# A change to a kernel

A Trainium2 kernel in raw Bass. Each change is traced through the code before it is run; then its result is given, and at the end why.

## The inputs

The reference program's inputs, by name, type and shape:

~~~text
L0_attn_x: float32 [8, 512, 256]
L0_attn_w_disp: float32 [256, 256]
L0_attn_b_disp: float32 [256]
L0_attn_w_val: float32 [256, 256]
L0_attn_b_val: float32 [256]
L0_attn_rel_pos_emb: float32 [32, 16]
L0_attn_w_state: float32 [16, 16]
L0_attn_b_state: float32 [16]
L0_attn_w_strain: float32 [16, 16]
L0_attn_b_strain: float32 [16]
L0_attn_w_state_i: float32 [16, 16]
L0_attn_w_state_j: float32 [16, 16]
L0_attn_w_pos: float32 [16, 16]
L0_attn_w_bond_out: float32 [16, 1]
L0_attn_b_bond_out: float32 [1]
L0_attn_w_damage: float32 [16, 16]
L0_attn_b_damage: float32 [16]
L0_attn_w_damage_out: float32 [16, 1]
L0_attn_b_damage_out: float32 [1]
L0_attn_w_cproj: float32 [256, 256]
L0_attn_b_cproj: float32 [256]
L0_ffn_gate_w: float32 [256, 64]
L0_ffn_gate_b: float32 [64]
L0_ffn_w1: float32 [64, 256, 1024]
L0_ffn_b1: float32 [64, 1024]
L0_ffn_w2: float32 [64, 1024, 256]
L0_ffn_b2: float32 [64, 256]
L1_attn_Wq: float32 [256, 256]
L1_attn_Wk: float32 [256, 256]
L1_attn_Wv: float32 [256, 256]
L1_attn_Wo: float32 [256, 256]
L1_attn_bo: float32 [256]
L1_attn_rel_emb: float32 [17]
L1_ffn_gate_W: float32 [256, 8]
L1_ffn_W1: float32 [8, 256, 128]
L1_ffn_b1: float32 [8, 128]
L1_ffn_W2: float32 [8, 128, 256]
L1_ffn_b2: float32 [8, 256]
L1_ffn_Ws1: float32 [256, 128]
L1_ffn_bs1: float32 [128]
L1_ffn_Ws2: float32 [128, 256]
L1_ffn_bs2: float32 [256]
L1_ffn_route_scale: float32 []
~~~

## The kernel

This version passes the check below. Parts that the changes do not touch are left out, as marked.

~~~python
from contextlib import ExitStack
import numpy as np
import concourse.bass as bass
from concourse import mybir
FP32 = mybir.dt.float32
BF16 = mybir.dt.bfloat16
U32 = mybir.dt.uint32
ALU = mybir.AluOpType
ACT = mybir.ActivationFunctionType
AX = mybir.AxisListType
P = 128
B, S, D = 8, 512, 256
TPB = S // P
DC = D // P
# ... lines 15 to 36 left out
def load_phase(core, x_dram, scratch):
    nc = core.nc
    with ExitStack() as ctx:
        x_in = core.semaphore("x_in")
        zeroed = core.semaphore("zeroed")
        spare_zeroed = core.semaphore("spare_zeroed")
        block = ctx.enter_context(nc.Block())
        @block.sync
        def _(sp):
            sp.dma_start(core.x[:, TPB:(B + 1) * TPB, :],
                         x_dram.rearrange("b (j p) d -> p (b j) d", p=P)).then_inc(x_in, 16)
            sp.wait_ge(spare_zeroed, 1)
            per = TPB
            for rows in scratch:
                view = rows.rearrange("(n p r) d -> n p r d", p=P, r=per)
                for m in range(rows.shape[0] // (P * per)):
                    sp.dma_start(view[m], core.x[:, (B + 1) * TPB:, :]).then_inc(core.cleared, 16)
                    core.clears += 1
            sp.wait_ge(x_in, 16)
        @block.gpsimd
        def _(pool):
            nc.gpsimd.memset(core.x[:, (B + 1) * TPB:, :], 0.0).then_inc(spare_zeroed, 1)
            nc.gpsimd.memset(core.x[:, 0:TPB, :], 0.0)
            nc.gpsimd.memset(core.ident[:, :], 0.0).then_inc(zeroed, 1)
            pool.wait_ge(zeroed, 1)
            nc.gpsimd.affine_select(out=core.ident[:, :], in_=core.ident[:, :], compare_op=ALU.not_equal,
                                    fill=1.0, base=0, pattern=[[-1, P]], channel_multiplier=1)
# ... lines 64 to 73 left out
class Norm:
    def __init__(self, core, ctx, name, xn_buffers=1, pad=0):
        nc = core.nc
        self.core, self.nc = core, nc
        sb = lambda n, s: ctx.enter_context(nc.sbuf_tensor(f"{name}_{n}", s, FP32))
        sem = lambda n: core.semaphore(f"{name}_{n}")
# ... lines 80 to 86 left out
        self.xn_t = [sb(f"xn_t{k}", [P, DC, pad + S]) for k in range(2)]
# ... lines 88 to 94 left out
    def dve_stats(self, i):
# ... lines 96 to 102 left out
        nc.vector.tensor_scalar(self.var_eps[:, :], self.mean_var[:, :, 1], EPS, None,
                                ALU.add).then_inc(self.var_ready, 1)
# ... lines 105 to 127 left out
    def dve_copy_t(self, i, k, guard=True, chunks=range(DC)):
# ... lines 129 to 132 left out
        for c in chunks:
            nc.vector.wait_ge(self.t_ready, i * DC + c + 1)
            nc.vector.tensor_copy(self.xn_t[k][:, c, self.pad:], self.tp[:, :]).then_inc(self.t_copied, 1)
    def wait_xn_t(self, eng, i):
        eng.wait_ge(self.t_copied, (i + 1) * DC)
def ffn1_phase(core, name, gate_w, w1, b1, w2, b2, ws1, bs1, ws2, bs2, route_scale):
# ... lines 139 to 144 left out
    with ctx:
        sb = lambda n, s, dt=FP32: ctx.enter_context(nc.sbuf_tensor(f"{name}_{n}", s, dt))
        ps = lambda n, s: ctx.enter_context(nc.psum_tensor(f"{name}_{n}", s, FP32))
        sem = lambda n: core.semaphore(f"{name}_{n}")
# ... lines 149 to 185 left out
        def _(sp):
            def load(dst, src, **kind):
                sp.dma_start(dst, src, **kind).then_inc(loaded, 16)
# ... lines 189 to 299 left out
        def _(dve):
            def gates(i, k):
# ... lines 302 to 324 left out
                nc.vector.tensor_tensor(gate[k][:, :, 0:E], part[0][:, :, :], part[1][:, :, :],
                                        ALU.add).then_inc(gate_ready, 1)
# ... lines 327 to 329 left out
            def add(i, k, n):
# ... lines 331 to 372 left out
def attn1_phase(core, name, parts_dram, wq, wk, wv, wo, bo, rel_emb):
    nc = core.nc
    NH = 16
# ... lines 376 to 388 left out
    TB = 2
# ... lines 390 to 393 left out
    with ctx:
        sb = lambda n, s, dt=FP32: ctx.enter_context(nc.sbuf_tensor(f"{name}_{n}", s, dt))
        ps = lambda n, s: ctx.enter_context(nc.psum_tensor(f"{name}_{n}", s, FP32))
        sem = lambda n: core.semaphore(f"{name}_{n}")
# ... lines 398 to 423 left out
        t_ps = [ps(f"t_ps{k}", [P, S]) for k in range(TB)]
# ... lines 425 to 453 left out
        out_ready = sem("out_ready")
# ... lines 455 to 510 left out
        def _(pe):
# ... lines 512 to 560 left out
            def values(i, k, m):
                t, h = divmod(m, NH)
                group, g = divmod(h, HG)
                wait_copied(i, m)
                if h == 0:
                    pe.wait_ge(o_copied, i * TPB + t + 1)
                for kb in range(t + 1):
                    last = nc.tensor.matmul(o_ps[g * VC:(g + 1) * VC, group * P:(group + 1) * P],
                                            v_sb[k][:, kb, h, :], prob_t[:, m % TR, kb * P:(kb + 1) * P],
                                            start=kb == 0, stop=kb == t)
                last.then_inc(pv_done, 1)
# ... lines 572 to 584 left out
            def output(n):
# ... lines 586 to 589 left out
                nc.tensor.matmul(misc[:, D:2 * D], ones[:, :], bo_sb[:, :], start=False,
                                 stop=True).then_inc(out_ready, 1)
# ... lines 592 to 641 left out
        def _(act):
            def empty(i, m):
# ... lines 644 to 646 left out
                nc.scalar.copy(prob_t[:, m % TR, 0:(t + 1) * P],
                               t_ps[m % TB][:, 0:(t + 1) * P]).then_inc(t_act, 1)
# ... lines 649 to 679 left out
        def _(dve):
# ... lines 681 to 709 left out
            def empty(i, m):
# ... lines 711 to 713 left out
                nc.vector.tensor_copy(prob_t[:, m % TR, 0:(t + 1) * P],
                                      t_ps[m % TB][:, 0:(t + 1) * P]).then_inc(t_dve, 1)
# ... lines 716 to 718 left out
            def divide(n):
# ... lines 720 to 723 left out
                nc.vector.tensor_tensor(ctx_sb[:, :].rearrange("p (h d) -> p h d", d=HD), o[:, :, 0:HD],
                                        inv[:, :, :].broadcast_to([P, NH, HD]), ALU.mult).then_inc(ctx_ready, 1)
# ... lines 726 to 728 left out
            def add_out(n, xt):
                dve.wait_ge(out_ready, n + 1)
                nc.vector.tensor_tensor(xt, misc[:, D:2 * D], xt, ALU.add).then_inc(out_added, 1)
# ... lines 732 to 795 left out
CAP = 128
class Sparse:
    def __init__(self, core, ctx, experts):
        nc = core.nc
        self.rows_in = nc.dram_tensor("rows_in", (experts * CAP, D), FP32, kind="Internal").ap()
        self.rows_out = nc.dram_tensor("rows_out", (experts * CAP, D), FP32, kind="Internal").ap()
def ffn0_phase(core, sparse, name, gate_w, gate_b, w1, b1, w2, b2):
# ... lines 803 to 805 left out
    R = 4
    NT = B * TPB
    NK = TPB * TOP
    ctx = ExitStack()
    with ctx:
        sb = lambda n, s, dt=FP32: ctx.enter_context(nc.sbuf_tensor(f"{name}_{n}", s, dt))
        sem = lambda n: core.semaphore(f"{name}_{n}")
# ... lines 813 to 819 left out
        def load_weights(sp, s, e):
            sp.dma_start(w1_sb[s][:, :, :], w1[e, :, :].rearrange("(c p) h -> p c h", p=P)).then_inc(w_loaded[s], 16)
            sp.dma_start(w2_sb[s][:, :, :], w2[e, :, :].rearrange("(c p) d -> p c d", p=P)).then_inc(w_loaded[s], 16)
            sp.dma_start(b2_sb[s][:, :], b2[bass.ds(e, 1), :].rearrange("o d -> (o d)").partition_broadcast(P)).then_inc(w_loaded[s], 16)
# ... lines 824 to 826 left out
def route(core, sparse, name, gate_w, gate_b, E, best, valid, place, load_weights, R):
    nc = core.nc
    NK = TPB * TOP
    NB = 4
    ctx = ExitStack()
    with ctx:
        sb = lambda n, s, dt=FP32: ctx.enter_context(nc.sbuf_tensor(f"{name}_{n}", s, dt))
        ps = lambda n, s: ctx.enter_context(nc.psum_tensor(f"{name}_{n}", s, FP32))
        sem = lambda n: core.semaphore(f"{name}_{n}")
# ... lines 836 to 840 left out
        before = sb("before", [P, P], BF16)
# ... lines 842 to 926 left out
        def _(dve):
# ... lines 928 to 935 left out
            def step(turn, k):
# ... lines 937 to 986 left out
                nc.vector.tensor_tensor(target[k][:, :, :], over[:, :, :], expert[:, :, :], ALU.add).then_inc(target_ready, 1)
# ... lines 988 to 992 left out
def experts(core, sparse, name, b1, E, H, R, w1_sb, w2_sb, b2_sb, w_loaded, load_weights):
# ... lines 994 to 997 left out
    with ctx:
        sb = lambda n, s, dt=FP32: ctx.enter_context(nc.sbuf_tensor(f"{name}_{n}", s, dt))
        ps = lambda n, s: ctx.enter_context(nc.psum_tensor(f"{name}_{n}", s, FP32))
        sem = lambda n: core.semaphore(f"{name}_{n}")
# ... lines 1002 to 1004 left out
        rows = [sb(f"rows{s}", [P, D]) for s in range(R)]
# ... lines 1006 to 1008 left out
        t_ps = ps("t_ps", [P, 512])
# ... lines 1010 to 1026 left out
        def _(sp):
            def load_rows(s, e):
                sp.dma_start(rows[s][:, :], sparse.rows_in[bass.ds(e * CAP, CAP), :]).then_inc(x_loaded[s], 16)
# ... lines 1030 to 1040 left out
        def _(pool):
            with pool.Fori(0, E // 2) as pair:
                for k in range(2):
# ... lines 1044 to 1046 left out
                    pool.dma_start(sparse.rows_out[bass.ds(e * CAP, CAP), :], y_sb[k][:, :]).then_inc(y_stored[k], 16)
# ... lines 1048 to 1117 left out
        def _(dve):
# ... lines 1119 to 1121 left out
            def prepare(e, k):
# ... lines 1123 to 1126 left out
                nc.vector.tensor_copy(rows_t[k][:, :, :],
                                      t_ps[:, 0:D].rearrange("p (c q) -> p c q", q=P)).then_inc(x_copied, 1)
            def finish(e, k, s, stored):
# ... lines 1130 to 1132 left out
                nc.vector.tensor_tensor(y_sb[k][:, :], y_ps[k][:, 0:D], b2_sb[s][:, :], ALU.add).then_inc(y_copied, 1)
# ... lines 1134 to 1147 left out
def combine(core, sparse, name, best, valid, place):
    nc = core.nc
    NK = TPB * TOP
    ctx = ExitStack()
    with ctx:
        sb = lambda n, s, dt=FP32: ctx.enter_context(nc.sbuf_tensor(f"{name}_{n}", s, dt))
        sem = lambda n: core.semaphore(f"{name}_{n}")
        shifted = sb("shifted", [P, B, TOP, TPB])
        total = sb("total", [P, B, 1, TPB])
        index = [sb(f"index{k}", [P, NK], U32) for k in range(2)]
# ... lines 1158 to 1171 left out
        def _(pool):
            with pool.Fori(0, B // 2) as pair:
                for k in range(2):
# ... lines 1175 to 1177 left out
                    for n in range(NK):
                        nc.gpsimd.indirect_dma_start(
                            out=back[k][:, n, :], out_offset=None, in_=sparse.rows_out,
                            in_offset=bass.IndirectOffsetOnAxis(ap=index[k][:, n:n + 1], axis=0),
                            bounds_check=sparse.rows_out.shape[0] - 1, oob_is_err=False).then_inc(gathered[k], 16)
        @block.vector
        def _(dve):
            def fetch(i, k):
                nc.vector.drain()
                nc.vector.tensor_copy(gate[k][:, :], shifted[:, i, :, :].rearrange("p r j -> p (r j)"))
                nc.vector.tensor_copy(index[k][:, :], place[:, i, :, :].rearrange("p r j -> p (r j)")).then_inc(index_ready, 1)
            def use(i, k, count):
                nc.vector.drain()
                dve.wait_ge(gathered[k], count)
                for r in range(TOP):
                    if r:
                        nc.vector.drain()
                    for j in range(TPB):
                        xt = core.tile(i + 1, j)
                        nc.vector.scalar_tensor_tensor(out=xt, in0=back[k][:, r * TPB + j, :],
                                                       scalar=gate[k][:, r * TPB + j:r * TPB + j + 1], in1=xt,
                                                       op0=ALU.mult, op1=ALU.add)
            nc.vector.tensor_tensor(shifted[:, :, :, :], best[:, :, :, :],
                                    best[:, :, 0:1, :].broadcast_to([P, B, TOP, TPB]), ALU.subtract).then_inc(shift_ready, 1)
            dve.wait_ge(exp_ready, 1)
            nc.vector.tensor_tensor(total[:, :, :, :], shifted[:, :, 0:1, :], shifted[:, :, 1:2, :], ALU.add)
            nc.vector.drain()
            nc.vector.tensor_tensor(total[:, :, :, :], total[:, :, :, :], shifted[:, :, 2:3, :], ALU.add)
# ... lines 1206 to 1208 left out
            nc.vector.tensor_tensor(shifted[:, :, :, :], shifted[:, :, :, :],
                                    total[:, :, :, :].broadcast_to([P, B, TOP, TPB]), ALU.mult)
# ... lines 1211 to 1217 left out
            with dve.Fori(0, B // 2 - 1) as pair:
                for k in range(2):
                    i = pair * 2 + k
                    use(i, k, (pair + 1) * (16 * NK))
                    fetch(i + 2, k)
# ... lines 1223 to 1229 stand in the diff
    BD = w_state.shape[0]
    NH = D // BD
    HH = P // BD
    HALF = NH // HH
    PAD = WIN
    DG = 4
    NQ = WIN // DG
    STEPS = HALF * NQ
    PG = P // HH
    GSTEPS = PG // DG
    GROUPS = STEPS // GSTEPS
    QROWS = P // DG
    SPAN = 2 * WIN
    NBLK = S // WIN
# ... lines 1244 to 1250 stand in the diff
    FIN = 4
    FIRST = 13
# ... lines 1253 to 1258 stand in the diff
    with ctx:
# ... lines 1260 to 1272 stand in the diff
        COLS = 5 * BD
        SM = COLS + 5 + WIN
        W_BOND, W_DAMAGE, B_STATE, B_STRAIN, B_DAMAGE, POS = range(COLS, COLS + 6)
        small = sb("small", [BD, SM])
        rel_t = sb("rel_t", [BD, WIN])
        w_pos_sb = sb("w_pos", [BD, BD])
        select = sb("select", [BD, HH, BD])
        small_rep = sb("small_rep", [P, SM])
        diag = sb("diag", [P, HH, BD])
# ... lines 1282 to 1288 stand in the diff
        token_b = sb("token_b", [P, 4, HALF])
        bond_act_b = sb("bond_act_b", [P, HALF])
        win = sb("win", [P, P])
# ... lines 1292 to 1294 left out
        band_before = sb("band_before", [P, WIN])
        col_bond = sb("col_bond", [P, 2 * DG - 1, HH])
        col_damage = sb("col_damage", [P, 2 * DG - 1, HH])
        early = sb("early", [P, WIN])
# ... lines 1299 to 1303 left out
        xn_t = [sb(f"xn_t{k}", [P, DC, PAD + S]) for k in range(NX)]
        xm_t = sb("xm_t", [P, DC, S])
        a_sb = [sb(f"a{h}", [P, PAD + S]) for h in range(HALF)]
# ... lines 1307 to 1312 stand in the diff
        top = sb("top", [P, TPB * NH, 1])
# ... lines 1314 to 1320 stand in the diff
        dmg_ps = ps("dmg_ps", [P, S])
        q_ps = [ps(f"q_ps{h}", [P, S]) for h in range(HALF)]
        tok_ps = ps("tok_ps", [P, S])
        t_ps = ps("t_ps", [P, 512])
# ... lines 1325 to 1331 left out
        pads_ready = sem("pads_ready")
# ... lines 1333 to 1373 left out
        w_copied_act = sem("w_copied_act")
        w_copied_dve = sem("w_copied_dve")
        out_ready = sem("out_ready")
        ctx_ready = sem("ctx_ready")
        ctx_turned = sem("ctx_turned")
        ctx_copied = sem("ctx_copied")
        proj_ready = sem("proj_ready")
# ... lines 1381 to 1386 stand in the diff
            return dg // GSTEPS * PG + dg % GSTEPS
        def places(x, d):
            first = x[:, d + 1:d + 1 + S]
            return bass.AP(tensor=first.tensor, offset=first.offset, ap=[first.ap[0], [GSTEPS, DG], [1, S]])
        def finishing(s, stage):
            x, now = divmod(s - FIRST, FIN)
# ... lines 1393 to 1400 stand in the diff
        def softmax_batch(s, q):
            i, now = divmod(s, STEPS)
            return i - 1 if now == q and i > 0 else None
        @block.sync
        def _(sp):
            def load(dst, src, **kind):
                sp.dma_start(dst, src, **kind).then_inc(loaded, 16)
            sp.dma_start(rel_t[:, :], rel_pos.rearrange("w d -> d w"),
                         allow_slow_non_contiguous=True).then_inc(rel_loaded, 16)
            sp.dma_start(w_pos_sb[:, :], w_pos).then_inc(rel_loaded, 16)
            for n, w in enumerate((w_state, w_state_i, w_state_j, w_strain, w_damage)):
                sp.dma_start(small[:, n * BD:(n + 1) * BD], w).then_inc(rel_loaded, 16)
            sp.dma_start(small[:, W_BOND:W_BOND + 1], w_bond).then_inc(rel_loaded, 16)
            sp.dma_start(small[:, W_DAMAGE:W_DAMAGE + 1], w_damage_out).then_inc(rel_loaded, 16)
            for n, b in enumerate((b_state, b_strain, b_damage)):
                sp.dma_start(small[:, B_STATE + n:B_STATE + n + 1],
                             b.rearrange("(d o) -> d o", o=1)).then_inc(rel_loaded, 16)
            sp.dma_start(w_disp_sb[:, :, :], w_disp.rearrange("(c p) n -> p c n", p=P)).then_inc(disp_loaded, 16)
            load(b_disp_sb[:, :], b_disp.rearrange("(h p) -> p h", p=P), allow_slow_non_contiguous=True)
            load(w_val_sb[:, :, :, :, :].rearrange("p c h r d -> p c (h r d)"), w_val.rearrange("(c p) n -> p c n", p=P))
            load(b_val_sb[:, :, :, :].rearrange("p h r d -> p (h r d)"), b_val.partition_broadcast(P))
# ... lines 1422 to 1425 left out
            def skew_weights(j):
# ... lines 1427 to 1429 left out
                for a in range(BPT):
                    row = TPB * NH * SPAN
                    rows = bass.AP(tensor=skew_dram.tensor, offset=a * WIN * row + 1,
                                   ap=[[row + 1, WIN], [SPAN, TPB * NH], [1, WIN]])
                    sp.dma_start(rows, bond[j % 2][a * WIN:(a + 1) * WIN, :, :, :].rearrange(
                        "p j h w -> p (j h) w")).then_inc(skew_stored, 16)
                if j:
# ... lines 1437 to 1445 stand in the diff
        def _(pool):
            nc.gpsimd.memset(diag[:, :, :], 1.0)
            nc.gpsimd.memset(win[:, :], 1.0)
            nc.gpsimd.memset(band_before[:, :], 1.0 / WIN)
# ... lines 1450 to 1453 left out
            nc.gpsimd.affine_select(out=diag[:, :, :], in_=diag[:, :, :], compare_op=ALU.is_ge, fill=0.0,
                                    base=0, pattern=[[-BD, HH], [0, BD]], channel_multiplier=1)
# ... lines 1456 to 1458 left out
            nc.gpsimd.affine_select(out=diag[:, :, :], in_=diag[:, :, :], compare_op=ALU.is_ge, fill=0.0,
                                    base=BD - 1, pattern=[[BD, HH], [0, BD]], channel_multiplier=-1).then_inc(diag_ready, 1)
            nc.gpsimd.affine_select(out=win[:, :], in_=win[:, :], compare_op=ALU.is_ge, fill=0.0,
                                    base=WIN - 1, pattern=[[-1, P]], channel_multiplier=1)
            nc.gpsimd.affine_select(out=band_before[:, :], in_=band_before[:, :], compare_op=ALU.is_ge, fill=0.0,
                                    base=WIN - 1 - P, pattern=[[-1, WIN]], channel_multiplier=1)
            nc.gpsimd.affine_select(out=early[:, :], in_=early[:, :], compare_op=ALU.is_ge, fill=MASKED,
                                    base=-(WIN - 1), pattern=[[1, WIN]], channel_multiplier=1)
# ... lines 1467 to 1477 left out
            def damage_chunk(n):
                i, q = divmod(n, STEPS)
                h, dg = divmod(q, NQ)
# ... lines 1481 to 1484 left out
                nc.gpsimd.tensor_tensor(dmg_buf[n % RING][:, :, :], places(c_sb[h], first_place(dg)),
                                        c_sb[h][:, PAD:].unsqueeze(1).broadcast_to([P, DG, S]),
                                        ALU.subtract).then_inc(dmg_pre, 1)
            def less_top(j):
                rows = bond[j % 2][:, :, :, :].rearrange("p j h w -> p (j h) w")
                pool.wait_ge(top_ready, j + 1)
                nc.gpsimd.tensor_tensor(rows, rows, top[:, :, :].broadcast_to([P, TPB * NH, WIN]),
                                        ALU.subtract).then_inc(soft_ready, 1)
            normalise(0)
            for k in range(NX):
                nc.gpsimd.memset(xn_t[k][:, :, 0:PAD], 0.0)
            for h in range(HALF):
# ... lines 1497 to 1503 stand in the diff
                i, q = divmod(s, STEPS)
                if s + 1 < CHUNKS:
                    damage_chunk(s + 1)
                j = softmax_batch(s, 3)
                if j is not None:
# ... lines 1509 to 1512 left out
        def _(pe):
            def columns(n, kind):
                i, q = divmod(n, STEPS)
                g, part = divmod(n, GSTEPS)
                if kind == 0:
# ... lines 1518 to 1521 left out
                else:
                    buf, bank, col = dmg_buf, dmg_ps, col_damage
# ... lines 1524 to 1530 left out
                last.then_inc((bond_used, dmg_used)[kind], 1)
# ... lines 1532 to 1535 left out
                                               core.ident[:, :])
                last.then_inc(logits_turned, 1)
            def turn_weights(m):
# ... lines 1539 to 1545 stand in the diff
                    bank = (t_ps, o_ps)[hp // 4]
                    last = nc.tensor.transpose(bank[:, hp % 4 * P:(hp % 4 + 1) * P],
                                               skewed[:, x, hp * P:(hp + 1) * P], core.ident[:, :])
                last.then_inc(w_turned, 1)
            def sums(m):
# ... lines 1551 to 1576 stand in the diff
                for c in range(DC):
                    last = nc.tensor.transpose(o_ps[:, D + c * P:D + (c + 1) * P], ctx_sb[:, c * P:(c + 1) * P],
                                               core.ident[:, :])
# ... lines 1580 to 1593 left out
            def turn_means(i, c):
                pe.wait_ge(tok_copied, i * NTP + XM + c)
                for j in range(TPB):
                    last = nc.tensor.matmul(tok_ps[:, j * P:(j + 1) * P], xn[:, j, c * P:(c + 1) * P],
                                            (band if j else band_first)[:, :], start=True, stop=j == 0)
                    if j:
                        last = nc.tensor.matmul(tok_ps[:, j * P:j * P + WIN], xn[:, j - 1, c * P:(c + 1) * P],
                                                band_before[:, :], start=False, stop=True)
                last.then_inc(tok_ready, 1)
            def make_q(i, h):
                if i:
                    pe.wait_ge(bond_pre, (i - 1) * STEPS + (h + 1) * NQ)
                pe.wait_ge(tok_copied, i * NTP + XM + DC)
                for c in range(DC):
                    nc.tensor.matmul(q_ps[h][:, :], token_w[:, c, h, TO_Q, :], xn_t[i % NX][:, c, PAD:],
# ... lines 1609 to 1613 left out
            def make_a(i, h):
                pe.wait_ge(tok_copied, i * NTP + (A0, A1)[h])
                for c in range(DC):
                    nc.tensor.matmul(tok_ps[:, :], token_w[:, c, h, TO_A, :], xn_t[i % NX][:, c, PAD:],
# ... lines 1618 to 1628 left out
            def token_weights():
# ... lines 1630 to 1642 left out
                nc.tensor.matmul(o_ps[:, 0:WIN], select[:, :, :].rearrange("k h d -> k (h d)"), small[:, POS:],
# ... lines 1644 to 1651 left out
                for h in range(HALF):
                    for c in range(DC):
                        n = h * DC + c
                        nc.tensor.matmul(token_ps[n][:, :], w_disp_t[:, h, c, :], inner[:, :, :, :].rearrange("p n h d -> p (n h d)"),
                                         start=True, stop=True).then_inc(token_w_ready, 1)
                pe.wait_ge(loaded, LOADED)
                for n, (m, x) in enumerate(((inner[:, 0, :, :], b_disp_sb), (state_mats[:, STATE_J, :, :], b_state2),
                                            (state_mats[:, STATE_I, :, :], b_state2), (inner[:, 3, :, :], b_disp_sb))):
                    last = nc.tensor.matmul(dmg_ps[:, n * HALF:(n + 1) * HALF], flat(m), x[:, :], start=True, stop=True)
# ... lines 1661 to 1664 left out
            nc.tensor.matmul(t_ps[0:BD, 0:WIN], w_pos_sb[:, :], rel_t[:, :], start=True, stop=True).then_inc(pos_ready, 1)
# ... lines 1666 to 1670 left out
            pe.wait_ge(token_w_dve, HALF)
            pe.wait_ge(token_w_act, HALF)
# ... lines 1673 to 1676 left out
            pe.wait_ge(pads_ready, 1)
            for s in range(LAST):
                i, q = divmod(s, STEPS)
                g = group_done(s, 3)
                if g is not None:
                    turn_logits(g)
                m = finishing(s, 0)
                if is_tile(m):
                    turn_weights(m)
# ... lines 1686 to 1699 stand in the diff
                    make_c(i, 1)
                if i < B and q == Q1_Q:
                    make_q(i, 1)
# ... lines 1703 to 1717 left out
        def _(act):
            def gelu_bond(n):
                buf = bond_buf[n % RING]
                act.wait_ge(bond_pre, n + 1)
                h = n % STEPS // NQ
                nc.scalar.activation(buf[:, :, :], buf[:, :, :], ACT.Gelu, bias=bond_act_b[:, h:h + 1]).then_inc(bond_act, 1)
            def gelu_damage(n):
                buf = dmg_buf[n % RING]
# ... lines 1726 to 1737 left out
            def copy_turned(m):
                act.wait_ge(w_turned, m + 1)
                if m:
                    act.wait_ge(out_ready, m)
                nc.scalar.copy(turned[:, 0:4, :], t_ps[:, :].rearrange("p (n t) -> p n t", t=P)).then_inc(w_copied_act, 1)
            def copy_token_w(c):
                for h in range(HALF):
# ... lines 1745 to 1771 left out
        def _(dve):
            def bond_chunk(n):
                i, q = divmod(n, STEPS)
                h, dg = divmod(q, NQ)
                if dg == 0:
                    nc.vector.drain()
                    dve.wait_ge(q_ready, i * HALF + h + 1)
# ... lines 1779 to 1786 left out
            def combine(g):
# ... lines 1788 to 1791 left out
                nc.vector.scalar_tensor_tensor(out=logits[:, :], in0=tanh[:, :], scalar=-5.0,
                                               in1=bond_ps[g % 2][:, :], op0=ALU.mult,
                                               op1=ALU.add).then_inc(combined, 1)
            def copy_logits(g):
                j, part = divmod(g, GROUPS)
                h, at = part // 2, slice(part % 2 * PG, (part % 2 + 1) * PG)
                turned_g = bond_ps[g % 2][:, :].rearrange("p (j d h) -> p j h d", j=TPB, d=PG)
                dst = bond[j % 2][:, :, h * HH:(h + 1) * HH, at]
                dve.wait_ge(logits_turned, g + 1)
                if part == 0 and j >= 2:
                    dve.wait_ge(skew_stored, (j - 1) * 16 * BPT)
                nc.vector.scalar_tensor_tensor(out=dst[:, 0, :, :], in0=turned_g[:, 0, :, :], scalar=bond_b[:, 0:1],
                                               in1=early[:, at].unsqueeze(1).broadcast_to([P, HH, PG]),
                                               op0=ALU.add, op1=ALU.add)
                nc.vector.tensor_scalar(dst[:, 1:, :, :], turned_g[:, 1:, :, :], bond_b[:, 0:1], None,
                                        ALU.add).then_inc(logits_copied, 1)
# ... lines 1808 to 1813 left out
            def inverse_sums(j):
                dve.wait_ge(exp_done, j + 1)
                nc.vector.tensor_reduce(inv_sum[j % 2][:, :, :].rearrange("p j h -> p (j h)"),
                                        bond[j % 2][:, :, :, :].rearrange("p j h w -> p (j h) w"), AX.X, ALU.add)
                nc.vector.drain()
                nc.vector.reciprocal(inv_sum[j % 2][:, :, :], inv_sum[j % 2][:, :, :])
            def copy_turned(m):
                dve.wait_ge(w_turned, m + 1)
                if m:
                    dve.wait_ge(out_ready, m)
                nc.vector.tensor_copy(turned[:, 4:8, :], o_ps[:, :].rearrange("p (n t) -> p n t", t=P)).then_inc(w_copied_dve, 1)
            def divide(m):
                j, x = divmod(m, TPB)
                if x == 0:
                    nc.vector.drain()
                dve.wait_ge(out_ready, m + 1)
                if m:
                    dve.wait_ge(ctx_turned, m)
                nc.vector.tensor_tensor(ctx_sb[:, :].rearrange("p (h d) -> p h d", d=BD),
# ... lines 1833 to 1850 stand in the diff
                    dve.wait_ge(proj_ready, m)
                nc.vector.tensor_copy(ctx_t[:, :, :], o_ps[:, D:2 * D].rearrange("p (c q) -> p c q", q=P)).then_inc(ctx_copied, 1)
            def add_projected(m):
                j, x = divmod(m, TPB)
                xt = core.tile(j + 1, x)
                dve.wait_ge(proj_ready, m + 1)
                nc.vector.tensor_tensor(xt, o_ps[:, 0:D], xt, ALU.add).then_inc(proj_added, 1)
            def copy_tokens(i, c):
                dve.wait_ge(tok_ready, i * NTP + XN + c + 1)
                nc.vector.tensor_copy(xn_t[i % NX][:, c, PAD:], tok_ps[:, :]).then_inc(tok_copied, 1)
            def copy_means(i, c):
                dve.wait_ge(tok_ready, i * NTP + XM + c + 1)
                if i:
                    dve.wait_ge(q_ready, i * HALF)
                nc.vector.tensor_copy(xm_t[:, c, :], tok_ps[:, :]).then_inc(tok_copied, 1)
            def copy_a(i, h):
                dve.wait_ge(tok_ready, i * NTP + (A0, A1)[h] + 1)
                nc.vector.tensor_scalar(a_sb[h][:, PAD:], tok_ps[:, :], token_b[:, 0, h:h + 1], None,
                                        ALU.add).then_inc(tok_copied, 1)
            def copy_c(i, h):
                dve.wait_ge(tok_ready, i * NTP + (C0, C1)[h] + 1)
                if i:
                    dve.wait_ge(dmg_pre, (i - 1) * STEPS + (h + 1) * NQ)
                nc.vector.tensor_scalar(c_sb[h][:, PAD:], tok_ps[:, :], token_b[:, 3, h:h + 1], None,
                                        ALU.add).then_inc(tok_copied, 1)
            def bn_stats(first, end):
                for i in range(first, end):
                    for j in range(TPB):
                        nc.vector.bn_stats(stats[:, i * TPB + j, :], core.tile(i + 1, j))
            def variances(first, end):
                nc.vector.drain()
                for t in range(first * TPB, end * TPB):
                    nc.vector.bn_aggr(mean_var[:, t, :], stats[:, t, :])
                nc.vector.drain()
                nc.vector.tensor_scalar(std[:, first * TPB:end * TPB], mean_var[:, first * TPB:end * TPB, 1], EPS, None,
                                        ALU.add).then_inc(var_ready, 1)
            def inverse_std(first, end, count):
                dve.wait_ge(std_ready, count)
                nc.vector.reciprocal(rstd[:, first * TPB:end * TPB], std[:, first * TPB:end * TPB]).then_inc(rstd_ready, 1)
            bn_stats(0, 1)
            variances(0, 1)
            nc.vector.tensor_copy(select[:, :, :], core.ident[0:BD, 0:BD].unsqueeze(1).broadcast_to([BD, HH, BD]))
# ... lines 1893 to 1899 left out
            for n in range(5):
                dst = state_mats[:, n, :, :] if n <= STATE_J else inner[:, 0 if n == STRAIN else 3, :, :]
                last = nc.vector.tensor_tensor(dst, diag[:, :, :], small_rep[:, n * BD:(n + 1) * BD].unsqueeze(1).broadcast_to([P, HH, BD]),
# ... lines 1903 to 1905 left out
            nc.vector.tensor_copy(small[:, POS:], t_ps[0:BD, 0:WIN]).then_inc(pos_copied, 1)
            nc.vector.tensor_copy(b_state2[:, :], small_rep[:, B_STATE:B_STATE + 1].broadcast_to([P, HALF]))
# ... lines 1908 to 1911 left out
            nc.vector.tensor_copy(w_disp_t[:, :, :, :].rearrange("p h c k -> p (h c k)"), bond_ps[0][:, :]).then_inc(disp_t_copied, 1)
            copy_tokens(0, 1)
            dve.wait_ge(rep_ready, 2)
            nc.vector.tensor_copy(small_rep[:, POS:], o_ps[:, 0:WIN]).then_inc(rep_copied, 1)
# ... lines 1916 to 1921 left out
            nc.vector.tensor_scalar(inv_count[:, :], inv_count[:, :], float(WIN), None, ALU.min)
            nc.vector.scalar_tensor_tensor(out=band[:, :], in0=win[:, :], scalar=1.0 / WIN, in1=core.ident[:, :],
# ... lines 1924 to 1930 left out
            for h in range(HALF):
                n = h * DC
                dve.wait_ge(token_w_ready, n + 1)
                nc.vector.tensor_copy(token_w[:, 0, h, 0:4, :].rearrange("p n k -> p (n k)"), token_ps[n][:, :])
                nc.vector.tensor_scalar(token_w[:, 0, h, TO_Q, :], token_ps[n][:, TO_A * P:(TO_A + 1) * P], -1.0, None,
                                        ALU.mult).then_inc(token_w_dve, 1)
# ... lines 1937 to 1942 stand in the diff
            for c in range(DC):
                copy_means(0, c)
            nc.vector.drain()
            nc.vector.scalar_tensor_tensor(out=bond_act_b[:, :], in0=token_b[:, 1, :], scalar=small_rep[:, B_STRAIN:B_STRAIN + 1],
                                           in1=token_b[:, 2, :], op0=ALU.add, op1=ALU.add)
# ... lines 1948 to 1952 left out
            dve.wait_ge(pads_ready, 1)
            bond_chunk(0)
            for s in range(LAST):
                i, q = divmod(s, STEPS)
                if s + 1 < CHUNKS:
                    bond_chunk(s + 1)
                m = finishing(s, 0)
                if is_tile(m):
                    copy_turned(m)
# ... lines 1962 to 1969 stand in the diff
                m = finishing(s, 3)
                if is_tile(m):
                    add_projected(m)
                g = group_done(s, 2)
                if g is not None:
                    combine(g)
# ... lines 1976 to 1981 stand in the diff
                    copy_c(i, 1)
                if i + 1 < B:
                    if q in (XN_Q, XN_Q + 1):
# ... lines 1985 to 1992 left out
                if j is not None:
                    find_top(j)
                j = softmax_batch(s, 7)
                if j is not None:
# ... lines 1997 to 2002 left out
                    inverse_std(1, B, 2)
def macaron(nc, t, out, phases="f0 a0 f0 f1 a1 f1"):
    with ExitStack() as ctx:
# ... lines 2006 to 2013 stand in the diff
                ffn0_phase(core, sparse, f"f0_{n}", *[t["L0_ffn_" + s] for s in
                           ("gate_w", "gate_b", "w1", "b1", "w2", "b2")])
            if ph == "f1":
# ... lines 2017 to 2023 stand in the diff
            if ph == "a1":
                attn1_phase(core, f"a1_{n}", parts, *[t["L1_attn_" + s] for s in
# ... lines 2026 to 2029 left out
_L0_ATTN = ("x", "w_disp", "b_disp", "w_val", "b_val", "rel_pos_emb", "w_state", "b_state", "w_strain", "b_strain",
# ... lines 2031 to 2035 left out
_INS = [part + n for part, names in (("L0_attn_", _L0_ATTN), ("L0_ffn_", _L0_FFN), ("L1_attn_", _L1_ATTN),
                                     ("L1_ffn_", _L1_FFN)) for n in names]
def kernel(**inputs):
# ... lines 2039 to 2044 left out
    for name in _INS:
# ... lines 2046 to 2048 left out
        tensors[name] = nc.dram_tensor(f"in_{name}_dram", a.shape, _mybir.dt.from_np(a.dtype),
                                       kind="ExternalInput").ap()
    x = inputs["L0_attn_x"]
    out = nc.dram_tensor("out_0_dram", tuple(x.shape), _mybir.dt.float32, kind="ExternalOutput").ap()
# ... lines 2053 to 2055 left out
~~~

## The check

Each version is built for the chip and then run in the instruction-level simulator with its race detector on. The run must end, and the outputs must be finite and agree with the reference within bounds. A version can fail by a data race, a semaphore race, a deadlock, NaN or inf, wrong values, a read of memory that it has not written, or a refusal by the build. The simulator fills memory that was never written with NaN and refuses most reads of bytes that still belong to an earlier tile.

## Change 1, to the kernel above

~~~diff
--- before.py
+++ after.py
@@ -1223,7 +1223,7 @@
             for k in range(2):
                 use(B - 2 + k, k, (B // 2) * (16 * NK))
 WIN = 32
-def attn0_phase(core, name, skew_dram, w_disp, b_disp, w_val, b_val, rel_pos, w_state, b_state, w_strain,
+def attn0_phase(core, name, skew_dram, val_dram, w_disp, b_disp, w_val, b_val, rel_pos, w_state, b_state, w_strain,
                 b_strain, w_state_i, w_state_j, w_pos, w_bond, b_bond, w_damage, b_damage,
                 w_damage_out, b_damage_out, w_cproj, b_cproj):
     nc = core.nc
@@ -1244,7 +1244,7 @@
     BPT = P // WIN
     HP = NH // 2
     RING = 3
-    NX = 3
+    NX = 2
     CHUNKS = B * STEPS
     ALL_GROUPS = B * GROUPS
     FINISHES = B * TPB
@@ -1253,6 +1253,7 @@
     LAST = CHUNKS + FIRST + TPB * FIN
     NTP = 8
     XN, XM, A0, C0, A1, C1 = 0, 2, 4, 5, 6, 7
+    V_Q = (3, 7)
     XN_Q, XM_Q, Q0_Q, A0_Q, C0_Q = 7, 9, 11, 12, 13
     A1_Q, C1_Q, Q1_Q = 1, 2, 3
     ctx = ExitStack()
@@ -1260,13 +1261,13 @@
         sb = lambda n, s, dt=FP32: ctx.enter_context(nc.sbuf_tensor(f"{name}_{n}", s, dt))
         ps = lambda n, s: ctx.enter_context(nc.psum_tensor(f"{name}_{n}", s, FP32))
         sem = lambda n: core.semaphore(f"{name}_{n}")
-        w_disp_sb = sb("w_disp", [P, DC, D])
         w_val_sb = sb("w_val", [P, DC, HP, 2, BD])
         w_out_sb = sb("w_out", [P, DC, D])
         b_out_sb = sb("b_out", [1, D])
         ones = sb("ones", [1, P])
         b_disp_sb = sb("b_disp", [P, HALF])
         b_val_sb = sb("b_val", [P, HP, 2, BD])
+        b_val_r = sb("b_val_r", [P, 2, HP, BD])
         bond_b = sb("bond_b", [P, 1])
         damage_b = sb("damage_b", [P, 1])
         STATE, STATE_I, STATE_J, STRAIN, DAMAGE = range(5)
@@ -1282,7 +1283,6 @@
         state_mats = sb("state_mats", [P, 3, HH, BD])
         inner = sb("inner", [P, 4, HH, BD])
         state_t = sb("state_t", [P, P])
-        w_disp_t = sb("w_disp_t", [P, HALF, DC, P])
         TO_A, TO_A_MEAN, TO_Q_MEAN, TO_C, TO_Q = range(5)
         token_w = sb("token_w", [P, DC, HALF, 5, P])
         b_state2 = sb("b_state2", [P, HALF])
@@ -1307,6 +1307,8 @@
         c_sb = [sb(f"c{h}", [P, PAD + S]) for h in range(HALF)]
         bond_buf = [sb(f"bond_buf{k}", [P, DG, S]) for k in range(RING)]
         dmg_buf = [sb(f"dmg_buf{k}", [P, DG, S]) for k in range(RING)]
+        w_disp_sb = dmg_buf[2][:, 0, :].rearrange("p (c n) -> p c n", c=DC)
+        w_disp_t = dmg_buf[2][:, 1, :].rearrange("p (h c k) -> p h c k", h=HALF, c=DC)
         tanh = sb("tanh", [P, S])
         logits = sb("logits", [P, S])
         bond = [sb(f"bond{k}", [P, TPB, NH, WIN]) for k in range(2)]
@@ -1314,7 +1316,8 @@
         inv_sum = [sb(f"inv_sum{k}", [P, TPB, NH]) for k in range(2)]
         skewed = sb("skewed", [P, TPB, NH * SPAN])
         turned = sb("turned", [P, HP, P])
-        vals = sb("vals", [P, NBLK, HP, 2, BD])
+        val_rows = sb("val_rows", [P, TPB, 2, HP * BD])
+        vals = sb("vals", [P, NBLK, 2, HP * BD])
         ctx_sb = sb("ctx", [P, D])
         ctx_t = sb("ctx_t", [P, DC, P])
         bond_ps = [ps(f"bond_ps{n}", [P, S]) for n in range(2)]
@@ -1381,6 +1384,8 @@
         proj_added = sem("proj_added")
         val_ready = sem("val_ready")
         val_copied = sem("val_copied")
+        val_stored = sem("val_stored")
+        val_loaded = sem("val_loaded")
         token_ps = (q_ps[0], q_ps[1], t_ps, o_ps)
         block = ctx.enter_context(nc.Block())
         def first_place(dg):
@@ -1393,8 +1398,11 @@
             return x - TPB if s >= FIRST and now == stage else None
         def is_tile(m):
             return m is not None and 0 <= m < FINISHES
-        def is_values(m):
-            return m is not None and m + TPB < FINISHES
+        def turns_before(s):
+            return min(max((s - FIRST - 1) // FIN + 1 - TPB, 0), FINISHES)
+        def values_before(s):
+            i, q = divmod(s, STEPS)
+            return min(2 * i + sum(v < q for v in V_Q), 2 * B)
         def group_done(s, lag):
             g, rest = divmod(s - lag + 1, GSTEPS)
             return g - 1 if rest == 0 and 0 < g <= ALL_GROUPS else None
@@ -1437,9 +1445,34 @@
                     sp.wait_ge(w_turned, j * TPB)
                 sp.wait_ge(skew_stored, (j + 1) * 16 * BPT)
                 sp.dma_start(skewed[:, :, :].rearrange("p j s -> p (j s)"), skew_dram).then_inc(skew_loaded, 16)
+            def store_values(i):
+                sp.wait_ge(val_copied, 2 * (i + 1))
+                if i:
+                    sp.wait_ge(val_loaded, i * TPB * 32)
+                sp.dma_start(val_dram[S:, :].rearrange("(x p) n -> p x n", p=P),
+                             val_rows[:, :, :, :].rearrange("p x r n -> p x (r n)")).then_inc(val_stored, 16)
+            def load_values(i, x):
+                sp.wait_ge(val_stored, (i + 1) * 16)
+                if i:
+                    sp.wait_ge(out_ready, (i - 1) * TPB + x + 1)
+                else:
+                    sp.wait_ge(pads_ready, 1)
+                for r in range(2):
+                    first = val_dram[S - WIN + x * P:, r * HP * BD:]
+                    blocks = bass.AP(tensor=first.tensor, offset=first.offset, ap=[[D, SPAN], [WIN * D, BPT], [1, HP * BD]])
+                    sp.dma_start(vals[r * SPAN:(r + 1) * SPAN, x * BPT:(x + 1) * BPT, r, :], blocks).then_inc(val_loaded, 16)
             sp.wait_ge(core.cleared, 16 * core.clears)
+            store_values(0)
+            load_values(0, 0)
+            load_values(0, 1)
             for j in range(B):
                 skew_weights(j)
+                load_values(j, 2)
+                load_values(j, 3)
+                if j + 1 < B:
+                    store_values(j + 1)
+                    load_values(j + 1, 0)
+                    load_values(j + 1, 1)
         REL_LOADED = 16 * 12
         LOADED = 16 * 7
         @block.gpsimd
@@ -1497,7 +1530,7 @@
                 nc.gpsimd.memset(a_sb[h][:, 0:PAD], 0.0)
                 nc.gpsimd.memset(c_sb[h][:, 0:PAD], 0.0)
             nc.gpsimd.memset(ones[:, :], 1.0)
-            nc.gpsimd.memset(vals[:, :, :, :, :], 0.0).then_inc(pads_ready, 1)
+            nc.gpsimd.memset(vals[:, :, :, :], 0.0).then_inc(pads_ready, 1)
             pool.wait_ge(pads_ready, 1)
             damage_chunk(0)
             for s in range(LAST):
@@ -1539,7 +1572,9 @@
                 j, x = divmod(m, TPB)
                 if x == 0:
                     pe.wait_ge(skew_loaded, (j + 1) * 16)
-                pe.wait_ge(val_copied, min(m + TPB, FINISHES))
+                before = values_before(FIRST + (m + TPB) * FIN)
+                if before:
+                    pe.wait_ge(val_copied, before)
                 if m:
                     pe.wait_ge(proj_added, m)
                 for hp in range(HP):
@@ -1551,26 +1586,29 @@
                 x = m % TPB
                 pe.wait_ge(w_copied_act, m + 1)
                 pe.wait_ge(w_copied_dve, m + 1)
+                pe.wait_ge(val_loaded, (m + 1) * 32)
                 for hp in range(HP):
                     for a in range(BPT):
                         last = nc.tensor.matmul(o_ps[a * WIN:(a + 1) * WIN, hp * 2 * BD:(hp + 1) * 2 * BD],
                                                 turned[:, hp, a * WIN:(a + 1) * WIN],
-                                                vals[:, x * BPT + a, hp, :, :].rearrange("p r d -> p (r d)"),
+                                                vals[:, x * BPT + a, :, hp * BD:(hp + 1) * BD],
                                                 start=True, stop=True)
                 last.then_inc(out_ready, 1)
-            def values(v):
-                i, x = divmod(v, TPB)
-                if x == 0:
+            def values(s, i, pair):
+                if pair == 0:
                     pe.wait_ge(tok_copied, i * NTP + XN + DC)
-                if v == 0:
+                if i == 0 and pair == 0:
                     pe.wait_ge(loaded, LOADED)
-                for a in range(BPT):
-                    at = (BPT * x + a) * WIN
+                if i or pair:
+                    pe.wait_ge(val_copied, 2 * i + pair)
+                if turns_before(s):
+                    pe.wait_ge(w_copied_act, turns_before(s))
+                for j in range(2):
+                    at = PAD + (2 * pair + j) * P
                     for c in range(DC):
-                        for r in range(2):
-                            last = nc.tensor.matmul(t_ps[r * SPAN:(r + 1) * SPAN, a * P:(a + 1) * P],
-                                                    xn_t[i % NX][:, c, at:at + SPAN], w_val_sb[:, c, :, r, :],
-                                                    start=c == 0, stop=c == DC - 1)
+                        last = nc.tensor.matmul(t_ps[:, j * D:(j + 1) * D], xn_t[i % NX][:, c, at:at + P],
+                                                w_val_sb[:, c, :, :, :].rearrange("p h r d -> p r h d"),
+                                                start=c == 0, stop=c == DC - 1)
                 last.then_inc(val_ready, 1)
             def turn_ctx(m):
                 pe.wait_ge(ctx_ready, m + 1)
@@ -1686,14 +1724,14 @@
                 m = finishing(s, 1)
                 if is_tile(m):
                     sums(m)
-                if is_values(m):
-                    values(m + TPB)
                 m = finishing(s, 2)
                 if is_tile(m):
                     turn_ctx(m)
                 m = finishing(s, 3)
                 if is_tile(m):
                     project(m)
+                if i < B and q in V_Q:
+                    values(s, i, V_Q.index(q))
                 if i < B and q == A1_Q:
                     make_a(i, 1)
                 if i < B and q == C1_Q:
@@ -1833,18 +1871,15 @@
                                         o_ps[:, 0:D].rearrange("p (h d) -> p h d", d=BD),
                                         inv_sum[j % 2][:, x, :].unsqueeze(2).broadcast_to([P, NH, BD]),
                                         ALU.mult).then_inc(ctx_ready, 1)
-            def copy_values(v):
-                x = v % TPB
-                dve.wait_ge(val_ready, v + 1)
-                if v >= TPB:
-                    dve.wait_ge(out_ready, v - TPB + 1)
-                for r in range(2):
-                    rows = slice(r * SPAN, (r + 1) * SPAN)
-                    last = nc.vector.tensor_tensor(
-                        vals[rows, BPT * x:BPT * (x + 1), :, r, :],
-                        t_ps[rows, :].rearrange("p (a h d) -> p a h d", a=BPT, d=BD),
-                        b_val_sb[rows, :, r, :].unsqueeze(1).broadcast_to([SPAN, BPT, HP, BD]), ALU.add)
-                last.then_inc(val_copied, 1)
+            def copy_values(i, pair):
+                dve.wait_ge(val_ready, 2 * i + pair + 1)
+                if i:
+                    dve.wait_ge(val_stored, i * 16)
+                nc.vector.tensor_tensor(
+                    val_rows[:, 2 * pair:2 * pair + 2, :, :].rearrange("p j r n -> p j (r n)"),
+                    t_ps[:, :].rearrange("p (j n) -> p j n", j=2),
+                    b_val_r[:, :, :, :].rearrange("p r h d -> p (r h d)").unsqueeze(1).broadcast_to([P, 2, D]),
+                    ALU.add).then_inc(val_copied, 1)
             def copy_ctx(m):
                 dve.wait_ge(ctx_turned, m + 1)
                 if m:
@@ -1937,6 +1972,7 @@
             nc.vector.tensor_scalar(col_bond[:, DG - 1, :], diag[:, :, 0], small_rep[:, W_BOND:W_BOND + 1], None, ALU.mult)
             nc.vector.tensor_scalar(col_damage[:, DG - 1, :], diag[:, :, 0], small_rep[:, W_DAMAGE:W_DAMAGE + 1], None, ALU.mult)
             dve.wait_ge(token_b_ready, 1)
+            nc.vector.tensor_copy(b_val_r[:, :, :, :], b_val_sb[:, :, :, :].rearrange("p h r d -> p r h d"))
             nc.vector.tensor_copy(token_b[:, :, :].rearrange("p n h -> p (n h)"), dmg_ps[:, 0:4 * HALF])
             nc.vector.tensor_scalar(damage_b[:, :], damage_b[:, :], 0.5, None, ALU.mult)
             nc.vector.tensor_scalar(bond_b[:, :], bond_b[:, :], -5.0, None, ALU.add)
@@ -1962,8 +1998,6 @@
                 m = finishing(s, 1)
                 if is_tile(m):
                     divide(m)
-                if is_values(m):
-                    copy_values(m + TPB)
                 m = finishing(s, 2)
                 if is_tile(m):
                     copy_ctx(m)
@@ -1976,6 +2010,8 @@
                 g = group_done(s, 3)
                 if g is not None:
                     copy_logits(g)
+                if i < B and q in V_Q:
+                    copy_values(i, V_Q.index(q))
                 if i < B and q == A1_Q:
                     copy_a(i, 1)
                 if i < B and q == C1_Q:
@@ -2006,8 +2042,9 @@
         core = Core(nc, ctx)
         sparse = Sparse(core, ctx, t["L0_ffn_w1"].shape[0])
         skew = nc.dram_tensor("skew", (P, TPB * (D // 16) * 2 * WIN), FP32, kind="Internal").ap()
+        val_rows = nc.dram_tensor("val_rows", (2 * S, D), FP32, kind="Internal").ap()
         parts = nc.dram_tensor("parts", (2, 3, D, S), BF16, kind="Internal").ap()
-        load_phase(core, t["L0_attn_x"], (sparse.rows_in, skew.rearrange("p (r d) -> (p r) d", d=D)))
+        load_phase(core, t["L0_attn_x"], (sparse.rows_in, skew.rearrange("p (r d) -> (p r) d", d=D), val_rows))
         for n, ph in enumerate(phases.split()):
             core.free_semaphores()
             if ph == "f0":
@@ -2017,7 +2054,7 @@
                 ffn1_phase(core, f"f1_{n}", *[t["L1_ffn_" + s] for s in
                            ("gate_W", "W1", "b1", "W2", "b2", "Ws1", "bs1", "Ws2", "bs2", "route_scale")])
             if ph == "a0":
-                attn0_phase(core, f"a0_{n}", skew, *[t["L0_attn_" + s] for s in
+                attn0_phase(core, f"a0_{n}", skew, val_rows, *[t["L0_attn_" + s] for s in
                             ("w_disp", "b_disp", "w_val", "b_val", "rel_pos_emb", "w_state", "b_state", "w_strain",
                              "b_strain", "w_state_i", "w_state_j", "w_pos", "w_bond_out", "b_bond_out", "w_damage",
                              "b_damage", "w_damage_out", "b_damage_out", "w_cproj", "b_cproj")])
~~~

### Trace

1. Hunks in order.
- Signature gains `val_dram`. `NX` goes 3 to 2. `V_Q = (3, 7)` is new.
- `w_disp_sb` and `w_disp_t` become views of `dmg_buf[2]`. `b_val_r` and `val_rows` are added, and `vals` is reshaped to `[P, NBLK, 2, HP * BD]`.
- Semaphores `val_stored` and `val_loaded` appear. `is_values` is replaced by `turns_before` and `values_before`.
- SP gains `store_values` and `load_values`, and a new issue order around `skew_weights`.
- Pool's memset of `vals` has one index fewer.
- PE: the wait in `turn_weights` changes, `sums` waits on `val_loaded`, and `values` fills `t_ps` with two row tiles per call.
- DVE: `copy_values` writes `val_rows`, and `b_val_r` is filled once.
- `macaron` adds DRAM `val_rows` (1024 by 256), clears it in `load_phase` and passes it on.

2. Constants. `skew` has `D // 16` heads, so BD=16 and NH=16; then HH=8, HALF=2, HP=8, NQ=8, STEPS=16, BPT=4, NBLK=16. `turn_weights(m)` runs at s=29+4m and `sums(m)` at s=30+4m. `values(i, pair)` runs at s=16i+3 and 16i+7.

3. Space per partition. Removed: 2048 + 2048 for the two `w_disp` tensors and 2\*544\*4=4352 for one `xn_t`. Added: 1024 for `b_val_r` and 4\*2\*128\*4=4096 for `val_rows`. `vals` keeps 16 KiB. The total falls by 3328 bytes.

4. Is two-deep `xn_t` safe? `copy_tokens(2, c)` overwrites `xn_t[0]` around s=23 and 24. Its last batch-0 reader is `values(0, 1)` at s=7. The write waits on `tok_ready` from a later PE matmul, and the tensor engine page of the Trainium skill says matmuls complete in program order. `values` reads from column PAD upward, at most PAD+3\*128+128=PAD+512, so no pad is read. This closes.

5. Does the alias in `dmg_buf[2]` get overwritten early? Its first ring use is `damage_chunk(2)`, which reads `c_sb`. `copy_c` fills `c_sb` after PE's make_c, which needs the `token_w` made from `w_disp_t`, so the data chain places the old reads first. Pool's exact wait is in lines 1481 to 1484, left out.

6. Bank `t_ps`. `values` fills columns 0 to 511, one 2 KiB bank. The group j=0 finishes both c trips before j=1 starts, so clearing the bits does no harm. At s=31, `turns_before` gives (31-14)//4+1-4=1, matching turn 0 at s=29; at s=35 it gives 2. In the other direction, at s=29 `values_before` gives 2+2=4, at s=37 it gives 5, and at s=153 the cap gives 16. `pe.wait_ge(val_copied, 2 * i + pair)` guards successive fills. Both directions are ordered.

7. Layout. The moving weights are turned to `p r h d`, so column r\*128+h\*16+d matches `b_val_r` and `val_rows`. `sums` reads `vals[:, blk, :, hp * BD:(hp + 1) * BD]`, shape [128, 2, 16], into 32 output columns in head order 2hp+r, as before. The bias copy follows `token_b_ready`, whose producer on PE waited for `loaded`. The drain after `copy_means` stands before its first use.

8. DRAM addresses. `load_values` starts at row 480+128x and reaches 480+384+96+63=1023, inside 1024. Rows 480 to 511 hold zeros from `load_phase`, whose two clears are covered by `sp.wait_ge(core.cleared, 16 * core.clears)`. The other halves of `vals` are zero from the memset, ordered by `pads_ready`.

9. Could the queue on SP deadlock? `copy_values(2, 0)` at s=35 needs `val_stored` 32, hence `store_values(1)`, which needs `val_copied` 4 (s=23) and `val_loaded` 128. It stands after `skew_weights(0)`, which turn 0 at s=29 needs anyway. `load_values(1, 0)` needs `out_ready` 1 (s=30) and `load_values(1, 1)` needs 2 (s=34). `skew_weights(1)` follows and feeds turn 4 at s=45. `load_values(1, 3)` needs `out_ready` 4 (s=42), then `store_values(2)` serves `copy_values(3, 0)` at s=51. The pattern shifts by 16 each batch. No cycle shows in the printed lines.

10. `val_stored` has one DMA per batch. SP itself waits `(i + 1) * 16` in `load_values(i, 0)` before the next store, so each count names one DMA. `store_values(i)` waits `i * TPB * 32`, which equals everything issued so far on `val_loaded`; that is a full total too.

11. Does the wait in `sums` name its own load? The increment is `.then_inc(val_loaded, 16)`, two DMAs per `load_values`. SP issues `load_values(0, 0)` and `load_values(0, 1)` back to back. The second call waits only on `val_stored` 16 and `pads_ready`, both already met, and never on `val_loaded`. Four DMAs are then in flight on one semaphore, able to bring it to 64. PE waits `pe.wait_ge(val_loaded, (m + 1) * 32)`; for m=0 that is 32. A mixture of partial engine increments from all four can reach 32 while a DMA of x=0 is still writing.

12. Does another wait close it? `sums(0)` follows turn 0, which waits `skew_loaded` 16. That skew DMA was issued on the same SP queue after `load_values(0, 0)` and `(0, 1)` but before `load_values(0, 2)` and `(0, 3)`, of which it says nothing; whether it covers the two before it is not settled here. `load_values(0, 2)` and `(0, 3)` are also issued without waiting on `val_loaded`, adding four further DMAs, up to 256. The first SP wait on this semaphore is 128 in `store_values(1)`, and no printed edge makes it precede `sums(0)`.

13. Middle and last trips. `load_values(1, 0)` and `(1, 1)` are separated by `out_ready` 1 and 2, not by completion. In the last batch `sums(28)` waits 928 while later loads may be pending. The pattern of loads in flight repeats in later batches, and with it likely the fault.

14. Weighing. Space, layout, `t_ps`, addresses and the SP order hold. The shared `val_loaded`, waited at partial counts with several loads outstanding, is met first, at `sums(0)`. The unordered read of `vals` is its consequence. The timing may be kind enough to give right values, but the missing order exists in every schedule, so the race detector should name the semaphore. The forecast is a semaphore race on `val_loaded`.

Verdict before the run: it fails with a semaphore race (chance of passing: 9 in 100).

### Result

The version failed with a semaphore race.

~~~text
SemaphoreRace: PE (I-6465) waits for semaphore $160 a0_1_val_loaded >= 864, which can be met by SP (I-2626) (incremented it to 848), SP (I-2627) (incremented it to 864) and also by SP (I-2626) (incremented it to 848), SP (I-2627) (incremented it to 864), SP (I-2630) (incremented it to 880), SP (I-2631) (incremented it to 896), SP (I-2642) (incremented it to 960): on hardware the wait may pass after either.
~~~

## Trying a fix

Steps 11 to 13 found the shared semaphore, but at other waits. PE's wait for 864 is `sums(26)`; SP's I-2626 and I-2627 are `load_values(6, 2)`, while I-2630 and I-2631, reaching 880 and 896, are `load_values(6, 3)`. Each load must wait for all earlier ones before adding to `val_loaded`.

~~~diff
--- before.py
+++ after.py
@@ -1453,4 +1453,6 @@
                              val_rows[:, :, :, :].rearrange("p x r n -> p x (r n)")).then_inc(val_stored, 16)
             def load_values(i, x):
+                if i or x:
+                    sp.wait_ge(val_loaded, (i * TPB + x) * 32)
                 sp.wait_ge(val_stored, (i + 1) * 16)
                 if i:
~~~

Before load m, SP now waits for m * 32, the total issued so far. Later increments therefore follow those counted by PE's (m + 1) * 32. The new wait needs only DMAs already issued on SP, so it adds no cycle, semaphore or space. The remaining risk is a fault this race hid, such as Pool reusing `dmg_buf[2]` in left-out lines. The direct cure outweighs that risk. Chance of passing: 87 in 100.

The patched version passed the check.

The run confirms that the added wait removes the race on `val_loaded`; the patched version was not run on a chip. It cures the fault but adds more order than needed: loads for different x no longer overlap, and SP's later work waits behind them. "Each load must wait for all earlier ones" is too strong, since a semaphore per x would also do. For i above 0 the new wait in `load_values(i, 0)` repeats the total that `store_values(i)` has just waited for; the wait in `store_values` is still needed, since it keeps the store from overwriting `val_dram` under the last load.

## Why change 1 failed

The rule comes from the skill's DMA page: while two DMAs in flight share one semaphore, a lower count can pass early, seen on trn2 as stale data. A later increment is harmless if ordered after the wait or after the increments it counted. A chip can thus read stale `vals`; not run.

Before the change no DMA filled `vals`: DVE's `copy_values` wrote it, and `val_copied` rose by one per completed tile.

The trace in hindsight. The verdict before the run was right, and so was the mechanism named in steps 11 and 12, several loads outstanding on one semaphore with a partial count awaited, but not the wait at which they placed it. Step 12 is false in "up to 256": four further DMAs make eight in all, and eight of 16 make 128, the very value that `store_values(1)` waits for. The finding does not depend on it.

Step 14 expected the wait at `sums(0)`, while the reported one is `sums(26)`. Why that wait is the one reported, the message does not show.

The result bears out step 13 only in part: the fault reported is in a later batch, at `sums(26)`. Step 5 rested partly on left-out lines. The patched version, with the rest of the change kept, supports steps 3 to 10 in the simulator only.

To carry over. When several DMAs share one semaphore and a consumer waits for less than the total issued, while the DMAs it counts may still be in flight, check that every later increment is ordered after that wait or after the increments it counts; otherwise give each slot its own semaphore, or wait for the earlier loads before issuing the next.
